# A change to a kernel

A Trainium2 kernel in raw Bass. Each change is traced through the code before it is run; then its result is given, and at the end why.

## The inputs

From the reference program:

~~~python
kernel_name = 'mk_gnn_preln_d1_gnn_r8_b2c915'
_drawn_inputs = setup_inputs
def setup_inputs(seed: int=0):
    np.random.seed(seed)
    _w = jnp.asarray
    def _rec_inputs():
        import jax
        import jax.numpy as jnp
        _gk = jax.random.key(seed)
        x = -0.000202 + 1 * jax.random.normal(jax.random.fold_in(_gk, 1), (6250, 128), jnp.float32)
        src = jax.random.randint(jax.random.fold_in(_gk, 2), (100000,), 0, 6250, jnp.int32)
        dst = jax.random.randint(jax.random.fold_in(_gk, 3), (100000,), 0, 6250, jnp.int32)
        _o = jnp.argsort(dst, stable=True)
        src = src[_o]
        dst = dst[_o]
        edge_attr_128 = 9.41057e-06 + 1 * jax.random.normal(jax.random.fold_in(_gk, 11), (100000, 128), jnp.float32)
        return (x, src, dst, edge_attr_128)
    x, src, dst, edge_attr_128 = _rec_inputs()
    def _L0_gnn_setup():
        import jax, jax.numpy as jnp
        import numpy as np
        ALPHA = 0.2
        N_NODES = 6250
        N_EDGES = 200000
        IN_F = 128
        OUT_F = 128
        key = jax.random.key(seed)
        k1, k2, k3, k4, k5 = jax.random.split(key, 5)
        x = jax.random.normal(k1, (N_NODES, IN_F), dtype=jnp.float32)
        edge = jax.random.randint(k2, (2, N_EDGES), 0, N_NODES, dtype=jnp.int64)
        edge_embed = jax.random.normal(k3, (N_EDGES, OUT_F), dtype=jnp.float32)
        a = jax.random.normal(k4, (OUT_F, IN_F + OUT_F), dtype=jnp.float32) * (1.414 * np.sqrt(2.0 / (OUT_F + IN_F + OUT_F)))
        a_2 = jax.random.normal(k5, (1, OUT_F), dtype=jnp.float32) * (1.414 * np.sqrt(2.0 / (1 + OUT_F)))
        return {'x': x, 'edge': edge, 'edge_embed': edge_embed, 'a': a, 'a_2': a_2}
    _L0_gnn_all = _L0_gnn_setup()
    _L0_gnn_in = {k: v for k, v in _L0_gnn_all.items() if k in ('a', 'a_2')}
    del _L0_gnn_all
    return {'x': x, 'src': src, 'dst': dst, 'edge_attr_128': edge_attr_128, 'L0_gnn_a': _L0_gnn_in['a'], 'L0_gnn_a_2': _L0_gnn_in['a_2']}
def setup_inputs(seed=0):
    import zlib
    import numpy as np
    out = dict(_drawn_inputs(seed))
    spreads = {}
    factors = {}
    for name, (base, spread) in spreads.items():
        noise = np.random.default_rng([zlib.crc32(name.encode()), seed]).standard_normal(out[name].shape)
        drawn = base * np.exp(spread * noise) if base else spread * noise
        out[name] = jnp.asarray(drawn.astype(out[name].dtype))
    for name, factor in factors.items():
        out[name] = (out[name] * factor).astype(out[name].dtype)
    return out
~~~

## The kernel

This version passes the check below. Parts that the changes do not touch are left out, as marked.

~~~python
from contextlib import ExitStack
import numpy as np
import concourse.bass as bass
from concourse import mybir
ALU = mybir.AluOpType
ACT = mybir.ActivationFunctionType
F32 = mybir.dt.float32
BF16 = mybir.dt.bfloat16
I16 = mybir.dt.int16
I32 = mybir.dt.int32
U32 = mybir.dt.uint32
AX_X = mybir.AxisListType.X
ENGINE = mybir.EngineType
P = 128
NODES, EDGES, FEAT = 6250, 100000, 128
EPS = 1e-5
SLOPE = 0.2
TINY = 1e-12
WINDOWS = -(-NODES // P)
BUCKETS = WINDOWS + 1
LAST_ROWS = NODES - (WINDOWS - 1) * P
COLS = EDGES // P
TAIL = EDGES - COLS * P
GT = 8
RG = 7
RT = GT * RG
ROUNDS = -(-(COLS + 1) // RT)
TILES = ROUNDS * RT
GROUPS = ROUNDS * RG
LAST_FULL = COLS - (GROUPS - 1) * GT
CHUNKS = [7, 14, 34, 26, 12, 5]
assert sum(CHUNKS) == GROUPS and RT >= BUCKETS - 1
FIRST_GROUP = [sum(CHUNKS[:c]) for c in range(len(CHUNKS))]
END_GROUP = [sum(CHUNKS[:c + 1]) for c in range(len(CHUNKS))]
NSTEPS = [n + RG for n in CHUNKS]
FIRST_STEP = [sum(NSTEPS[:c]) for c in range(len(CHUNKS))]
STEPS = sum(NSTEPS)
UNITS = STEPS // RG
MAXT = max(CHUNKS) * GT
FULL = len(CHUNKS) - 2
STEP_MASK = (1 << 18) - GT * P
assert STEPS * GT * P <= STEP_MASK and STEPS % RG == 0
SLOTS = 2 * RG
ROW = FEAT + 4
PROB, PLACE = FEAT, FEAT + 1
SPAN = 9
RING = 56
ROWS = 64
SHIFT = 14
EXACT = 1 << 23
NW = 3
FIN_UNITS = -(-WINDOWS // NW)
ADD_LAG = 2
BACKS = RG
PER_BANK = 3
X_PART = 12
LAST_TILES = COLS + 1 - (GROUPS - 1) * GT
NO_CHECK = "the table's entries are clamped on chip"
FETCH = 5
AHEAD = 3
LEAD = RG - 2
PLACE_BUFS = 4
BLOCKS = -(-TILES // P)
PLAN = [
    ("stats",), ("hots", 0), ("dots", 0, 12), ("count", 0), ("dots", 12, 17), ("base", 0), ("dots", 17, WINDOWS), ("nodes",),
    ("feed", 0, 1), ("feed", 1, 5, "hots", 1), ("base", 1), ("feed", 6, 1), ("feed", 7, 6, "self"), ("table", 0),
    ("feed", 13, 7, "hots", 2), ("base", 2), ("feed", 20, 1), ("pairs", 0, 0, 14, 21, 4), ("feed", 29, 4), ("table", 1),
    ("pairs", 1, 0, 21, 33, 4), ("feed", 45, 2), ("feed", 47, 7, "hots", 3), ("base", 3), ("feed", 54, 1), ("table", 2), ("feed", 55, 11),
    ("pairs", 2, 0, 28, 66, 3), ("feed", 78, 2, "hots", 4), ("base", 4), ("feed", 80, 1), ("table", 3),
    ("pairs", 2, 28, 35, 81, 3), ("pairs", 2, 35, 41, 84, 2), ("feed", 86, 2), ("table", 4), ("feed", 88, 3, "hots", 5), ("base", 5),
    ("feed", 91, 1), ("table", 5), ("pairs", 3, 0, 14, 92, 1), ("pairs", 3, 14, 28, 94, 2), ("pairs", 3, 28, 33, 98, 0),
    ("pairs", 4, 0, 19, 98, 0), ("pairs", 5, 0, 12, 98, 0),
]
def ring_slot(g):
    return (g + SHIFT) % RING
def chunk_of(g):
    return max(c for c in range(len(CHUNKS)) if FIRST_GROUP[c] <= g)
def reads_before(g):
    n = 1
    for what, *at in PLAN:
        if what == "feed" and at[2:3] == ["hots"]:
            n += sum(at[0] + j < g for j in range(at[1]))
    return n
def parts_to(c):
    return sum(next((at[1] for what, *at in PLAN if what == "feed" and at[2:] == ["hots", d]), 1) for d in range(c))
def run_feeds(engine, g0, n, feed_group):
    hi = g0 + n - 1
    assert not any(g0 < g <= hi for g in FIRST_GROUP)
    if g0 < RG:
        for g in range(g0, hi):
            feed_group(g, chunk_of(g0))
    elif n > 2:
        with engine.Fori(g0, hi) as g:
            feed_group(g, chunk_of(g0))
    elif n == 2:
        feed_group(g0, chunk_of(g0))
    feed_group(hi, chunk_of(hi + 1))
def share(total, part, parts):
    return range(total * part // parts, total * (part + 1) // parts)
def stretches(c, s0, s1, g0, per):
    whole = (s1 - s0) // RG
    cuts = {0, whole}
    for r in range(whole):
        a, b = s0 + RG * r, s0 + RG * (r + 1)
        ends = b + FETCH > NSTEPS[c] or (c == 0 and a == 0) or c >= FULL
        if ends or any(per and g0 + per * r < g <= g0 + per * (r + 1) for g in [*FIRST_GROUP, GROUPS]):
            cuts |= {r, r + 1}
    cuts = sorted(cuts)
    return list(zip(cuts, cuts[1:])), whole
def run_pairs(engine, c, s0, s1, g0, per, step):
    after = {(j + 1) * RG // per - 1: j for j in range(per)}
    runs, whole = stretches(c, s0, s1, g0, per)
    for lo, hi in runs:
        def body(r):
            for j in range(RG):
                at = FIRST_STEP[c] + s0 + j
                which = s0 + RG * r + j, at % RG, r + at // RG, j < RG - 1
                if j in after:
                    step(c, *which, g0 + per * r + after[j], chunk_of(g0 + per * lo + after[j] + 1))
                else:
                    step(c, *which, None, None)
        if hi - lo == 1:
            body(lo)
        else:
            with engine.Fori(lo, hi) as r:
                body(r)
    left = s1 - s0 - RG * whole
    if left:
        after = {(j + 1) * left // per - 1: j for j in range(per)} if whole == 0 else {}
        for j in range(left):
            at = FIRST_STEP[c] + s0 + RG * whole + j
            which = s0 + RG * whole + j, at % RG, at // RG, j < left - 1
            g = g0 + after[j] if j in after else None
            step(c, *which, g, None if g is None else chunk_of(g + 1))
def dve_hots(c):
    return 6 if c >= FULL else 4
def hot_buffer(k):
    return 2 if k == RG - 1 else k % 2
def gnn_kernel(nc, x, src, edge_attr, a, a_2, out):
    ctx = ExitStack()
    with ctx:
        def sb(name, shape, dt):
            return ctx.enter_context(nc.sbuf_tensor(name, shape, dt))
        def sem(name):
            return ctx.enter_context(nc.semaphore(name))
        ordered = nc.dram_tensor("ordered_rows", [STEPS * GT * P, ROW], F32, kind="Internal").ap()
        self_part = nc.dram_tensor("self_part", [P, WINDOWS * ROW], F32, kind="Internal").ap()
        places = nc.dram_tensor("places", [TILES, P], BF16, kind="Internal").ap()
        feed = sb("feed", [P, SLOTS * GT * ROW], F32)
        back = sb("back", [P, BACKS * GT * ROW], F32)
        acc = sb("acc", [P, (BUCKETS + SPAN - 1) * ROW], F32)
        table = sb("table", [65, STEPS * GT], I32)
        hots = sb("hots", [P, 3 * GT, P], F32)
        place_rows = sb("place_rows", [P, PLACE_BUFS, GT * P], BF16)
# ... lines 155 to 158 left out
        bucket = sb("bucket", [P, TILES], BF16)
        dest = sb("dest", [P, SLOTS * GT], I32)
        junk = sb("junk", [P, GT, P], BF16)
        chosen = sb("chosen", [P, GT, BUCKETS + 1], F32)
# ... lines 163 to 209 left out
        FIN_SLOTS = -(-2 * WINDOWS * FEAT // (GT * BUCKETS))
        LAST_OVER = max(g for g in range(GROUPS) if ring_slot(g) < FIN_SLOTS)
# ... lines 212 to 216 left out
        placeT = hots[:, 20:24, :].bitcast(BF16).rearrange("p c f -> p (c f)")[:, 0:BLOCKS * P]
        stats = feed[:, (SLOTS * GT - 3) * ROW:(SLOTS * GT - 3) * ROW + 6 * WINDOWS]
        psum = ctx.enter_context(nc.psum_tensor("psum", [P, 8 * 512], F32))
        psum_sets = psum[:, 0:6 * 512].rearrange("p (s b f) -> p s b f", s=2, b=3)
        SCORES = 6
        SPARE, FIRST_TILE = 400, 504
        PIECE = 13 * GT
        CONSTS, EDGE_W, NUMBERS, LANES, ZERO = 7, 0, FEAT, 192, 192 + P
        assert FEAT + BUCKETS <= LANES
        assert SPARE >= GT * BUCKETS and SPARE + PIECE <= FIRST_TILE and SPARE + 2 * BUCKETS <= FIRST_TILE and MAXT // GT < ROWS
        def pair_pieces(c):
            npairs = NSTEPS[c] * GT
            return [(lo, min(npairs, lo + PIECE)) for lo in range(0, npairs, PIECE)]
        def pieces_to(c):
            return sum(len(pair_pieces(d)) for d in range(c))
        def bank(b, lo, n, rows=P):
            return psum[0:rows, b * 512 + lo:b * 512 + lo + n]
        names = """a_loaded src_loaded pool_set released landed fed vec hots_made totals_done totals_read rows_known sums_done tiles_done bases_done rank_ready rank_picked rank_summed row_bits dest_done
            place16_done first_done started_done pairs_done table_done place_made placeT_done placeT_copied place_stored
            weights_step weights_copied consts_done stats_done mean_done var_done std_done
            self_done self_copied self_saved parts_done acc_zero
            edge_dots place_hot_done chosen_done extra_set piece_read zed_done node_scores leaky_done prob_done tagged
            dve_hot apart_done act_hot step_done rest_cleared relu_done dots_done first_rows selfT_done selfT_copied self_scaled pool_added rest_zero acc_done inv_done scaledT_done scaledT_copied
            out_ready self_added result_done final_loaded kept_done stored""".split()
        (a_loaded, src_loaded, pool_set, released, landed, fed, vec, hots_made, totals_done, totals_read, rows_known, sums_done, tiles_done, bases_done, rank_ready, rank_picked, rank_summed, row_bits, dest_done,
         place16_done, first_done, started_done, pairs_done, table_done, place_made, placeT_done, placeT_copied, place_stored,
         weights_step, weights_copied, consts_done, stats_done, mean_done, var_done, std_done,
         self_done, self_copied, self_saved, parts_done, acc_zero,
         edge_dots, place_hot_done, chosen_done, extra_set, piece_read, zed_done, node_scores, leaky_done, prob_done, tagged,
         dve_hot, apart_done, act_hot, step_done, rest_cleared, relu_done, dots_done, first_rows, selfT_done, selfT_copied, self_scaled, pool_added, rest_zero, acc_done, inv_done, scaledT_done, scaledT_copied,
         out_ready, self_added, result_done, final_loaded, kept_done, stored) = (sem(n) for n in names)
        x_sem = [sem(f"x{n}") for n in range((WINDOWS - 1) // X_PART + 1)]
        load_sem = [sem(f"load{k}") for k in range(RG)]
        place_sem = [sem(f"place{k}") for k in range(RG)]
        filled = [sem(f"filled{c}") for c in range(len(CHUNKS))]
        scattered = [sem(f"scattered{k}") for k in range(RG)]
        back_sem = [sem(f"back{k}") for k in range(RG)]
        feed_g = feed[:, :].rearrange("p (g r) -> p g r", r=GT * ROW)
        back_g = back[:, :].rearrange("p (g r) -> p g r", r=GT * ROW)
        edge_cols = edge_attr[0:COLS * P, :].rearrange("(p t) f -> p t f", t=COLS)
        ordered_g = ordered.rearrange("(g p u) r -> g p (u r)", p=P, u=GT)
        acc_w = acc[:, :].rearrange("p (w r) -> p w r", r=ROW)
        node_terms = back[:, 0:WINDOWS * FEAT // 2].bitcast(BF16).rearrange("p (w f) -> p w f", f=FEAT)
        fin_x = ring[:, 0:2 * WINDOWS * FEAT].bitcast(F32).rearrange("p (w f) -> p w f", f=FEAT)
        own_rows = feed[:, 0:WINDOWS * FEAT].rearrange("p (w f) -> p w f", f=FEAT)
        assert WINDOWS * FEAT <= RG * GT * ROW and ROUNDS % 2 == 0
        last_T = hots[:, 0:2 * NW, :].rearrange("p (s k) f -> p s k f", s=2)
        def x_windows(dst):
            whole = x[0:(WINDOWS - 1) * P, :].rearrange("(w p) f -> p w f", p=P)
            parts = [(dst[:, w:w + X_PART, 0:FEAT], whole[:, w:w + X_PART, :]) for w in range(0, WINDOWS - 1, X_PART)]
            return parts + [(dst[0:LAST_ROWS, WINDOWS - 1, 0:FEAT], x[(WINDOWS - 1) * P:NODES, :])]
        PRODUCT, ADD = 32, 64
        LAST_WIN, LAST_OUT = (BUCKETS - 1) * ROW, 5 * 512 + (PER_BANK - 1) * (FEAT + 1)
        def load_values(engine, S, what, n, most):
            _, vals = nc.values_load_multi_w_load_instructions(
                table[what:what + 1, bass.ds(S * GT, n)], engines=[engine],
                min_val=0, max_val=most, skip_runtime_bounds_check_because=NO_CHECK)
            return [nc.s_assert_within(v, 0, most, skip_runtime_bounds_check_because=NO_CHECK) for v in vals]
        LAST = len(CHUNKS) - 1
        FINAL_LOADS = (WINDOWS - 1) // X_PART + 1 + 1
        FULL_STEP = FIRST_STEP[FULL]
        def aparts(c, S):
            return (S - FIRST_STEP[c]) * (GT - dve_hots(c)) + sum(NSTEPS[d] * (GT - dve_hots(d)) for d in range(c))
        def scatters(k, c):
            return GT * -(-(END_GROUP[c] - k) // RG) - (GT - LAST_TILES if c == LAST and k == RG - 1 else 0)
        def row_tags(slot):
            return feed_g[:, bass.ds(slot, 1), :].rearrange("p g (u r) -> p (g u) r", r=ROW)
        FILL_AHEAD, HEAD_FILLS = 8, 2
        fill_chunk = [max(c for c in range(len(CHUNKS)) if FIRST_STEP[c] <= RG * u) for u in range(UNITS)]
        fill_at = {(0, 3): 2, (0, 5): 3, (0, 6): 4, (1, 1): 5, (1, 3): 6, (1, 5): 7, (2, 0): 8, (2, 2): 9, (2, 4): 10}
        assert fill_chunk[HEAD_FILLS] == 1 and list(fill_at.values()) == list(range(HEAD_FILLS, 3 + FILL_AHEAD))
        for u in range(3 + FILL_AHEAD, UNITS):
            assert RG * (u - FILL_AHEAD) <= FIRST_GROUP[fill_chunk[u]] and u - FILL_AHEAD < ROUNDS - 2
        block = ctx.enter_context(nc.Block())
        @block.sync
        def _(sp):
            def load(g, slot, k):
                sp.dma_start(row_tags(slot)[:, :, 0:FEAT], edge_cols[:, bass.ds(g * GT, GT), :])\
                  .then_inc(load_sem[k], 16)
            def load_places(g, k):
                rows = places[bass.ds(g * GT, GT), :].rearrange("(a t) p -> a (t p)", a=1)
                sp.dma_start(place_rows[:, bass.ds(g % PLACE_BUFS, 1), :].rearrange("p a n -> p (a n)"),
                             rows.to_broadcast([P, GT * P])).then_inc(place_sem[k], 16)
            sp.dma_start(src_row[:, 0:COLS], src[0:COLS * P].rearrange("(p t) -> p t", t=COLS)).then_inc(src_loaded, 16)
            sp.wait_ge(pool_set, 1)
            sp.dma_start(src_row[0:TAIL, COLS:COLS + 1],
                         src[COLS * P:EDGES].rearrange("(p t) -> p t", t=1)).then_inc(src_loaded, 16)
            for n, (dst, part) in enumerate(x_windows(acc_w)):
                if dst.shape[0] < P:
                    sp.wait_ge(pool_set, 3)
                sp.dma_start(dst, part).then_inc(x_sem[n], 16)
            def fill(r, c):
                sp.dma_start(ordered_g[bass.ds(r * RG, RG), :, :].rearrange("g p r -> p g r"),
                             empty[:, :, :].to_broadcast([P, RG, GT * ROW])).then_inc(filled[c], 16)
            load(0, 0, 0)
# ... lines 312 to 315 left out
            def announce(r, k):
                sp.wait_ge(load_sem[k], 16 * (r + 1))
                sp.wait_ge(place_sem[k], 16 * (r + 1))
                sp.sem_inc(landed, 1)
            def next_places(r, k):
                sp.wait_ge(place_hot_done, r * RG + k + AHEAD - PLACE_BUFS + 1)
                load_places(r * RG + k + AHEAD, (k + AHEAD) % RG)
            announce(0, 0)
            load_places(AHEAD, AHEAD)
            announce(0, 1)
            for k in range(2, RG):
                load(k, k, k)
            load(RG, RG, 0)
            for g in range(1, RG + LEAD):
                if g + 1 < RG + LEAD:
                    announce((g + 1) // RG, (g + 1) % RG)
                next_places(g // RG, g % RG)
                if g < RG:
                    load(RG + g, RG + g, g)
            def pass_ahead(r, k):
                r, k = r + (k + LEAD) // RG, (k + LEAD) % RG
                announce(r, k)
                if not isinstance(r, int) or r * RG + k + AHEAD < GROUPS:
                    next_places(r, k)
            def later_round(r):
                for k in range(RG):
                    if not isinstance(r, int):
                        if k == 0:
                            fill(r + FILL_AHEAD, c)
                    elif (r, k) in fill_at:
                        fill(fill_at[r, k], fill_chunk[fill_at[r, k]])
                    elif k == 0 and 3 <= r < UNITS - FILL_AHEAD:
                        fill(r + FILL_AHEAD, fill_chunk[r + FILL_AHEAD])
                    sp.wait_ge(scattered[k], 16 * GT * r)
                    load((r + 1) * RG + k, ((r + 1) % 2) * RG + k, k)
                    pass_ahead(r, k)
            for r in range(1, 3):
                later_round(r)
            for c in [*range(1, len(CHUNKS)), None]:
                rounds = [r for r in range(3, ROUNDS - 2) if (fill_chunk + [None] * FILL_AHEAD)[r + FILL_AHEAD] == c]
                if len(rounds) < 3 or c is None:
                    for r in rounds:
                        later_round(r)
                else:
                    with sp.Fori(rounds[0], rounds[-1] + 1) as r:
                        later_round(r)
            sp.wait_ge(leaky_done, LAST_OVER + 1)
            sp.wait_ge(dest_done, LAST_OVER + 1)
            for dst, part in x_windows(fin_x):
                sp.dma_start(dst, part).then_inc(final_loaded, 16)
            own = self_part.rearrange("p (w r) -> p w r", r=ROW)
            r = ROUNDS - 2
            for k in range(RG):
                sp.wait_ge(scattered[k], 16 * GT * r)
                slot = ((r + 1) % 2) * RG + k
                if k < RG - 1:
                    load((r + 1) * RG + k, slot, k)
                else:
                    last = feed_g[:, slot, :].rearrange("p (u r) -> p u r", r=ROW)
                    sp.dma_start(last[:, 0:LAST_FULL, 0:FEAT],
                                 edge_cols[:, COLS - LAST_FULL:COLS, :]).then_inc(load_sem[k], 16)
                    sp.wait_ge(load_sem[k], 16 * (r + 2))
                    sp.dma_start(last[0:TAIL, LAST_FULL, 0:FEAT], edge_attr[COLS * P:EDGES, :]).then_inc(load_sem[k], 16)
                    sp.wait_ge(load_sem[k], 16 * (r + 3))
                pass_ahead(r, k)
            for k in range(LEAD, RG):
                announce(ROUNDS - 1, k)
            def start_chunk(c):
                for k in range(RG):
                    sp.wait_ge(scattered[k], 16 * scatters(k, c))
                for S in range(FIRST_STEP[c], FIRST_STEP[c] + FETCH):
                    k = S % RG
                    sp.wait_ge(step_done, S - RG + 1)
                    sp.dma_start(back_g[:, k:k + 1, :], ordered_g[bass.ds(S, 1), :, :].rearrange("g p r -> p g r")).then_inc(back_sem[k], 16)
            start_chunk(LAST - 1)
            sp.wait_ge(self_saved, 16)
            sp.dma_start(own_rows, own[:, :, 0:FEAT]).then_inc(final_loaded, 16)
            start_chunk(LAST)
            out_w = out[0:(WINDOWS - 1) * P, :].rearrange("(w p) f -> p w f", p=P)
            for i in range(WINDOWS // RG):
                sp.wait_ge(result_done, RG * (i + 1))
                n = RG if i < WINDOWS // RG - 1 else RG - 1
                sp.dma_start(out_w[:, RG * i:RG * i + n, :], fin_x[:, RG * i:RG * i + n, :]).then_inc(stored, 16)
            sp.dma_start(out[(WINDOWS - 1) * P:NODES, :], fin_x[0:LAST_ROWS, WINDOWS - 1, :]).then_inc(stored, 16)
            sp.wait_ge(stored, 16 * (WINDOWS // RG + 1))
        @block.gpsimd
        def _(pool):
            pool.memset(src_row[:, COLS:TILES], WINDOWS * P).then_inc(pool_set, 1)
            pool.memset(acc_w[:, :, FEAT:ROW], 0.0).then_inc(pool_set, 1)
            pool.memset(acc_w[:, WINDOWS - 1, 0:FEAT], 0.0).then_inc(pool_set, 1)
# ... lines 406 to 432 left out
            pool.iota(psum_set[:, (MAXT + RT) // (2 * GT) * 2 * GT:], [[3 * 512, (GT + (MAXT + RT) % (2 * GT)) // GT], [0, GT]],
                      base=0, channel_multiplier=0, allow_small_or_imprecise_dtypes=True).then_inc(pool_set, 1)
            tags = feed[:, :].rearrange("p (n r) -> p n r", r=ROW)
            pool.memset(tags[:, :, FEAT:ROW], 0.0).then_inc(pool_set, 1)
            pool.iota(lanes[:, :], [[1, P]], base=0, channel_multiplier=0,
# ... lines 438 to 444 left out
            pool.affine_select(out=earlier[:, :], in_=earlier[:, :], compare_op=ALU.is_gt, fill=0.0, base=0,
                               pattern=[[1, ROWS]], channel_multiplier=-1).then_inc(extra_set, 1)
            pool.wait_ge(extra_set, 5)
            pool.affine_select(out=pick[:, :], in_=pick[:, :], compare_op=ALU.not_equal, fill=1.0, base=1 - ROWS,
                               pattern=[[0, ROWS]], channel_multiplier=1).then_inc(extra_set, 1)
            def scatter_round(r, parity):
                for k in range(RG):
                    slot = parity * RG + k
                    first = isinstance(r, int) and r == 0 and k == 0
                    if not first:
                        pool.wait_ge(fed, r * RG + k + 1)
                    if not isinstance(r, int) or r > 0:
                        pool.wait_ge(scattered[k], r * (16 * GT))
                    if isinstance(r, int) and r * RG + k in FIRST_GROUP:
                        of = FIRST_GROUP.index(r * RG + k)
                        pool.wait_ge(filled[of], 16 * fill_chunk.count(of))
                    pool.sem_inc(released, 1)
                    for u in range(LAST_TILES if isinstance(r, int) and r == ROUNDS - 1 and k == RG - 1 else GT):
                        n = slot * GT + u
                        if first and u < GT - 1:
                            pool.wait_ge(first_rows, u + 1)
                        elif first:
                            pool.wait_ge(fed, 1)
                        pool.indirect_dma_start(
                            out=ordered, out_offset=bass.IndirectOffsetOnAxis(ap=dest[:, n:n + 1], axis=0),
                            in_=feed[:, n * ROW:(n + 1) * ROW], in_offset=None,
                        ).then_inc(scattered[k], 16)
            r = 0
            while r < ROUNDS:
                run = 0
                while r + run < ROUNDS - 1 and not any(RG * (r + run) <= g < RG * (r + run + 1) for g in FIRST_GROUP):
                    run += 1
                if r % 2 == 0 and run >= 4:
                    with pool.Fori(r // 2, (r + run) // 2) as i:
                        scatter_round(2 * i, 0)
                        scatter_round(2 * i + 1, 1)
                    r += run // 2 * 2
                else:
                    scatter_round(r, r % 2)
                    r += 1
            pool.wait_ge(final_loaded, 16 * FINAL_LOADS)
            for n in range(1, FIN_UNITS, 2):
                at = slice(NW * n, NW * n + NW)
                pool.wait_ge(self_scaled, n // 2 * NW + NW)
                pool.tensor_tensor(fin_x[:, at, :], fin_x[:, at, :], own_rows[:, at, :], ALU.add).then_inc(pool_added, 1)
        @block.scalar
        def _(act):
# ... lines 492 to 515 left out
            def fill(r):
                act.dma_start(ordered_g[r * RG:(r + 1) * RG, :, :].rearrange("g p r -> p g r"),
                              empty[:, :, :].to_broadcast([P, RG, GT * ROW])).then_inc(filled[fill_chunk[r]], 16)
            for r in range(HEAD_FILLS):
                fill(r)
            def node_relu():
                act.wait_ge(var_done, 1)
                act.activation(rstd[:, :], moments[:, :, 1], ACT.Sqrt, bias=eps_col[:, :]).then_inc(std_done, 1)
                for w in range(WINDOWS):
                    act.activation(acc[:, w * ROW:w * ROW + FEAT], acc[:, w * ROW:w * ROW + FEAT], ACT.Relu,
                                   bias=moments[:, w, 0:1]).then_inc(relu_done, 1)
            def windows_of(n):
                return slice(NW * n, min(WINDOWS, NW * n + NW))
            def save(n):
                at = windows_of(n)
                act.wait_ge(self_done, n + 1)
                act.copy(acc_w[:, at, 0:FEAT], bank(2 + n % 2, 0, (at.stop - at.start) * P).rearrange("p (k f) -> p k f", f=P))\
                   .then_inc(self_copied, 1)
# ... lines 534 to 548 left out
            def scale_rows(g):
                tags = row_tags(g % SLOTS)
                act.wait_ge(leaky_done, g + 1)
                act.activation(tags[:, :, PROB], leaky[:, bass.ds(g % 2, 1), :].rearrange("p a t -> p (a t)"),
                               ACT.Exp, scale=-1.0).then_inc(prob_done, 1)
                act.activation(tags[:, :, PLACE], place16[:, bass.ds(g * GT, GT)], ACT.Copy).then_inc(tagged, 1)
                act.wait_ge(dest_done, g + 1)
                act.wait_ge(prob_done, g + 1)
                for u in range(GT):
                    emb = tags[:, u, 0:FEAT]
                    last = act.activation(emb, emb, ACT.Copy, scale=tags[:, u, PROB:PROB + 1])
                    if isinstance(g, int) and g == 0 and u < GT - 1:
                        last.then_inc(first_rows, 1)
                last.then_inc(fed, 1)
            def feed_group(g, c):
                if not isinstance(g, int) or g > 0:
                    scale_rows(g - 1)
                if isinstance(g, int) and g == GROUPS - 1:
                    scale_rows(g)
                if isinstance(g, int) and (0, g) in fill_at:
                    fill(fill_at[0, g])
            def read_back(S, k):
                act.dma_start(back_g[:, k:k + 1, :],
                              ordered_g[bass.ds(S, 1), :, :].rearrange("g p r -> p g r")).then_inc(back_sem[k], 16)
            def start_chunk(c):
                if 0 < c < LAST - 1:
                    act.wait_ge(step_done, FIRST_STEP[c] - RG + FETCH)
                for q in range(RG):
                    act.wait_ge(scattered[q], 16 * scatters(q, c))
                if c < LAST - 1:
                    for S in range(FIRST_STEP[c], FIRST_STEP[c] + FETCH):
                        read_back(S, S % RG)
            def step(c, s, k, turn):
                S = FIRST_STEP[c] + s
                if not isinstance(S, int) or S >= 2:
                    act.wait_ge(step_done, S - 1)
                if not isinstance(s, int) or s + FETCH < NSTEPS[c]:
                    read_back(S + FETCH, (k + FETCH) % RG)
                act.wait_ge(back_sem[k], 16 * (turn + 1))
                if isinstance(S, int) and S == 0:
                    act.wait_ge(self_saved, 16)
                if not isinstance(S, int) or S > 0:
                    act.wait_ge(act_hot, S)
                tags = back_g[:, k, :].rearrange("p (u r) -> p u r", r=ROW)
# ... lines 593 to 605 left out
            def paired(c, s, k, turn, more, g, of):
                step(c, s, k, turn)
                if g is not None:
                    feed_group(g, of)
            for what, *at in PLAN:
                if what == "stats":
                    node_relu()
                elif what == "feed" and len(at) > 2:
                    for j in range(at[1]):
                        feed_group(at[0] + j, None)
                        for n in share(FIN_UNITS, j, at[1]) if at[2] == "self" else ():
                            self_unit(n)
                elif what == "feed":
                    run_feeds(act, *at[:2], feed_group)
                elif what == "pairs":
                    if at[1] == 0:
                        start_chunk(at[0])
# ... lines 623 to 635 left out
        def _(pe):
# ... lines 637 to 651 left out
            def hots_of(g, u, n):
                return hots_ring[:, bass.ds(ring_slot(g), 1), u * BUCKETS:(u + n) * BUCKETS]
            def totals(c, part, parts, g=None):
                if g is not None:
                    pe.wait_ge(rank_picked, g + 1)
                todo = share(CHUNKS[c], part, parts)
                for n in todo:
                    pe.wait_ge(hots_made, FIRST_GROUP[c] + n + 1)
                    last = pe.matmul(bank(SCORES, 0, GT * BUCKETS, ROWS), slide[:, ROWS - n:2 * ROWS - n],
                                     hots_of(FIRST_GROUP[c] + n, 0, GT).rearrange("p a n -> p (a n)"),
                                     start=n == todo[0], stop=n == todo[-1])
                last.then_inc(totals_done, 1)
            def base_sums(c):
                pe.wait_ge(rows_known, parts_to(c + 1))
                if c == 0:
                    pe.wait_ge(extra_set, 6)
                n = CHUNKS[c]
                pe.matmul(bank(SCORES, SPARE, BUCKETS, n), earlier[0:n, 0:n], group_rows[0:n, :], start=True, stop=True)
                pe.matmul(bank(SCORES, SPARE + BUCKETS, BUCKETS, n), every[0:n, 0:n], group_rows[0:n, :], start=True, stop=True)                  .then_inc(sums_done, 1)
            def block_ranks(g, c):
                if isinstance(g, int) and g == FIRST_GROUP[c]:
                    pe.wait_ge(bases_done, c + 1)
                if not isinstance(g, int) or g > 0:
                    pe.wait_ge(chosen_done, g)
                group = pick[:, bass.ds(g - FIRST_GROUP[c], 1)].to_broadcast([ROWS, P])
                for part in range(2):
                    pe.matmul(bank(SCORES, 0, GT * BUCKETS), group,
# ... lines 679 to 685 left out
            def table_sums(c):
                pe.wait_ge(bases_done, c + 1)
                pe.matmul(bank(SCORES, FIRST_TILE, 1, BUCKETS), tiles_before[0:1, c % 2, :], ident[0:1, 0:1], start=True, stop=True)\
                  .then_inc(first_done, 1)
                pe.wait_ge(started_done, c + 1)
                for n, (lo, hi) in enumerate(pair_pieces(c)):
                    if n > 0:
                        pe.wait_ge(piece_read, pieces_to(c) + n)
                    pe.matmul(bank(SCORES, SPARE, hi - lo, 65), ones_bf[0:BUCKETS, 0:65], started[:, lo:hi],
                              start=True, stop=True).then_inc(pairs_done, 1)
            def self_product(n):
                pe.wait_ge(selfT_copied, n + 1)
                if n >= 2:
                    pe.wait_ge(self_copied, n - 1)
                for k in range(min(WINDOWS, NW * n + NW) - NW * n):
                    last = pe.matmul(bank(2 + n % 2, k * P, P), last_T[:, n % 2, k, :], A1w[:, :], start=True, stop=True)
                last.then_inc(self_done, 1)
            def self_unit(n):
                if n == 0:
                    pe.wait_ge(relu_done, WINDOWS)
                if n >= 2:
                    pe.wait_ge(selfT_copied, n - 1)
                for k, w in enumerate(range(NW * n, min(WINDOWS, NW * n + NW))):
                    last = pe.transpose(bank(n % 2, k * P, P), acc_w[:, w, 0:FEAT], ident[:, :])
                last.then_inc(selfT_done, 1)
                if n > 0:
                    self_product(n - 1)
                if n == FIN_UNITS - 1:
                    self_product(n)
            def look_up(g):
                pe.wait_ge(place_hot_done, g + 1)
                pe.wait_ge(rank_picked, g + 1)
                if isinstance(g, int):
                    pe.wait_ge(totals_read, reads_before(g))
                for u in range(GT):
                    for part in range(3):
                        last = pe.matmul(bank(SCORES, u * BUCKETS, BUCKETS), place_hot[:, u * P:(u + 1) * P],
                                         score_parts[:, part, :], start=part == 0, stop=part == 2)
                last.then_inc(node_scores, 1)
            def feed_group(g, c, sort=None):
                if not isinstance(g, int) or g < GROUPS - 1:
                    block_ranks(g + 1, c)
                    if sort is not None:
                        totals(*sort, g + 1)
                    look_up(g + 1)
            ahead = []
            def step(c, s, k, turn, more, g, of):
                S = FIRST_STEP[c] + s
                if g is not None and (not isinstance(g, int) or g < GROUPS - 1):
                    block_ranks(g + 1, of)
                outs = ahead.pop() if ahead else load_values(ENGINE.PE, S, PRODUCT, GT, LAST_OUT)
                if not isinstance(S, int) or S >= 2:
                    pe.wait_ge(acc_done, S - 1)
                if isinstance(S, int) and S == 0:
                    pe.wait_ge(rest_zero, 1)
                pe.matmul(psum_sets[:, bass.ds(S % 2, 1), 0, 0:PER_BANK * (FEAT + 1)], zeros[:, 0:P], zeros[:, :],
                          start=True, stop=False, skip_group_check=True)
                for u in range(GT):
# ... lines 744 to 759 left out
            for what, *at in PLAN:
# ... lines 761 to 780 left out
                elif what == "pairs":
                    if at[1] == 0:
                        pe.wait_ge(table_done, at[0] + 1)
                    run_pairs(pe, *at, step)
            pe.wait_ge(acc_done, STEPS)
            def last_products(n):
                pe.wait_ge(scaledT_copied, n + 1)
                if n >= 2:
                    pe.wait_ge(result_done, NW * (n - 1))
                for k in range(min(WINDOWS, NW * n + NW) - NW * n):
                    last = pe.matmul(bank(2 + n % 2, k * P, P), last_T[:, n % 2, k, :], A2T[:, :], start=True, stop=True)
                last.then_inc(out_ready, 1)
# ... lines 793 to 802 left out
        def _(dve):
            made = [0]
            def done(ins):
                made[0] += 1
                ins.then_inc(vec, 1)
                dve.wait_ge(vec, made[0])
# ... lines 809 to 814 left out
            def make_hots(g, n):
                shape = [P, n * GT, BUCKETS]
                dve.tensor_tensor(hots_ring[:, ring_slot(g):ring_slot(g) + n, :].rearrange("p g (t w) -> p (g t) w", w=BUCKETS),
                                  bank(CONSTS, NUMBERS, BUCKETS).rearrange("p (a w) -> p a w", a=1).to_broadcast(shape),
                                  bucket[:, g * GT:(g + n) * GT].rearrange("p (t a) -> p t a", a=1).to_broadcast(shape),
                                  ALU.is_equal).then_inc(hots_made, n)
            def add_totals(c, part):
                n = parts_to(c) + part + 1
                dve.wait_ge(totals_done, n)
                rows = group_rows if part == 0 else more_rows
                dve.tensor_reduce(rows[:, :], bank(SCORES, 0, GT * BUCKETS, ROWS).rearrange("p (u b) -> p b u", u=GT),
                                  axis=AX_X, op=ALU.add).then_inc(totals_read, 1)
                dve.wait_ge(totals_read, n)
                if part == 0:
                    dve.sem_inc(rows_known, 1)
                else:
                    dve.tensor_tensor(group_rows[:, :], group_rows[:, :], more_rows[:, :], ALU.add).then_inc(rows_known, 1)
# ... lines 832 to 849 left out
            def table_chunk(c):
# ... lines 851 to 859 left out
                for n, (lo, hi) in enumerate(pair_pieces(c)):
                    dve.wait_ge(pairs_done, pieces_to(c) + n + 1)
                    dve.tensor_scalar(win[:, lo:hi], bank(SCORES, SPARE, hi - lo, 65), -1.0, None, ALU.add).then_inc(piece_read, 1)
                dve.wait_ge(piece_read, pieces_to(c + 1))
                s0 = FIRST_STEP[c]
# ... lines 865 to 868 left out
                done(dve.tensor_tensor(passed, steps, steps[:, :, 0:1].to_broadcast([65, npairs // GT, GT]), ALU.subtract))
                dve.tensor_scalar(adds[:, :, 0], steps[ADD:ADD + 1, :, 0], row, None, ALU.mult).then_inc(vec, 1)
                dve.tensor_scalar(adds[:, :, 1], passed[ADD:ADD + 1, :, GT - 1], row, None, ALU.mult).then_inc(vec, 1)
                dve.tensor_scalar(wrap, since, float(PER_BANK), float(512 - PER_BANK * wide), ALU.is_ge, ALU.mult)\
                   .then_inc(vec, 1)
# ... lines 874 to 883 left out
            def node_stats():
# ... lines 885 to 900 left out
                dve.scalar_tensor_tensor(out=var, in0=var, scalar=1.0 / FEAT, in1=half_gap, op0=ALU.mult,
                                         op1=ALU.add).then_inc(var_done, 1)
            def node_dots(lo, hi):
                dve.wait_ge(weights_copied, 4)
                for w in range(lo, hi):
                    dve.wait_ge(relu_done, w + 1)
                    dve.scalar_tensor_tensor(out=node_terms[:, w, :], in0=acc[:, w * ROW:w * ROW + FEAT], scalar=1.0,
                                             in1=node_w[:, :], op0=ALU.mult, op1=ALU.mult,
                                             accum_out=score[:, w:w + 1]).then_inc(dots_done, 1)
            def nodes():
                dve.wait_ge(std_done, 1)
                done(dve.reciprocal(rstd[:, :], rstd[:, :]))
                dve.wait_ge(dots_done, WINDOWS)
                full, rest = score[:, :], score_rest[:, 0:WINDOWS]
                done(dve.tensor_tensor(full, full, rstd[:, :], ALU.mult))
                done(dve.tensor_copy(score_parts[:, 0, 0:WINDOWS], full))
                done(dve.tensor_tensor(rest, full, score_parts[:, 0, 0:WINDOWS], ALU.subtract))
                done(dve.tensor_copy(score_parts[:, 1, 0:WINDOWS], rest))
                done(dve.tensor_tensor(rest, rest, score_parts[:, 1, 0:WINDOWS], ALU.subtract))
                dve.tensor_copy(score_parts[:, 2, 0:WINDOWS], rest).then_inc(parts_done, 1)
# ... lines 921 to 939 left out
            def start_places(g):
                dve.wait_ge(landed, g + 1)
                dve.tensor_scalar(place_hot[:, :], place_rows[:, bass.ds(g % PLACE_BUFS, 1), :].rearrange("p a n -> p (a n)"),
                                  lane[:, :], None, ALU.is_equal).then_inc(place_hot_done, 1)
            def pick_ranks(g):
                dve.wait_ge(rank_ready, g + 1)
                dve.tensor_tensor(row_parts[:, :, :], bank(SCORES, 0, GT * BUCKETS).rearrange("p (t w) -> p t w", w=BUCKETS),
                                  hots_ring[:, bass.ds(ring_slot(g), 1), :].rearrange("p a (t w) -> p (a t) w", w=BUCKETS),
                                  ALU.mult).then_inc(rank_picked, 1)
            def edge_dot(g, u):
                dve.scalar_tensor_tensor(out=junk[:, u, :],
                                         in0=feed[:, bass.ds(((g % SLOTS) * GT + u) * ROW, FEAT)],
                                         scalar=1.0, in1=bank(CONSTS, EDGE_W, FEAT), op0=ALU.mult, op1=ALU.mult,
                                         accum_out=chosen[:, u, BUCKETS:BUCKETS + 1]).then_inc(edge_dots, 1)
            def start_group(g, todo=(), c=None, part=None):
                start_places(g)
                for u in range(GT):
                    if u == GT // 2:
                        for h in todo:
                            make_hots(h, 1)
                        pick_ranks(g)
                    edge_dot(g, u)
                    rank_rows(g, u)
                    if todo and u == GT - 2:
                        add_totals(c, part)
# ... lines 965 to 982 left out
            def feed_group(g, c):
                end_group(g)
                if not isinstance(g, int) or g < GROUPS - 1:
                    start_group(g + 1)
            def feed_and_make(g0, n, c):
                for j in range(n):
                    todo = [FIRST_GROUP[c] + i for i in share(CHUNKS[c], j, n)]
                    end_group(g0 + j)
                    start_group(g0 + j + 1, todo, c, j)
# ... lines 992 to 996 left out
                def wait():
                    dve.wait_ge(step_done, S + 1)
                    if not isinstance(S, int) or S > 0:
                        dve.wait_ge(acc_done, S)
# ... lines 1001 to 1012 left out
            def add_back(S):
                if isinstance(S, int) and S >= FULL_STEP:
                    add_step(S, load_values(ENGINE.DVE, S, ADD, 1, LAST_WIN)[0], None)
                else:
                    add_step(S, *load_values(ENGINE.DVE, S, ADD, 2, LAST_WIN))
            def step(c, s, k, turn, more, g, of):
                S = FIRST_STEP[c] + s
# ... lines 1020 to 1066 left out
            for S in range(STEPS - ADD_LAG, STEPS):
                add_back(S)
            dve.wait_ge(acc_done, STEPS)
            total = acc_w[:, 0:WINDOWS, PROB]
            done(dve.tensor_scalar(denom[:, :], total, 0.0, TINY, ALU.is_equal, ALU.mult))
# ... lines 1072 to 1078 left out
            def add_self(n):
                for w in range(NW * n, min(WINDOWS, NW * n + NW)):
                    dve.scalar_tensor_tensor(out=fin_x[:, w, :], in0=own_rows[:, w, :], scalar=kept[:, w:w + 1],
                                             in1=fin_x[:, w, :], op0=ALU.mult, op1=ALU.add).then_inc(self_added, 1)
            def result(n):
                dve.wait_ge(out_ready, n + 1)
                for k, w in enumerate(range(NW * n, min(WINDOWS, NW * n + NW))):
                    if n % 2:
                        dve.wait_ge(pool_added, n // 2 + 1)
                    else:
                        dve.wait_ge(self_added, w - NW * (n // 2) + 1)
                    dve.scalar_tensor_tensor(out=fin_x[:, w, :], in0=bank(2 + n % 2, k * P, P), scalar=inv[:, w:w + 1],
                                             in1=fin_x[:, w, :], op0=ALU.mult, op1=ALU.add).then_inc(result_done, 1)
# ... lines 1092 to 1097 left out
_INS = [("x", F32), ("src", I32), ("edge_attr_128", F32), ("L0_gnn_a", F32), ("L0_gnn_a_2", F32)]
def kernel(x, src, dst, edge_attr_128, L0_gnn_a, L0_gnn_a_2):
# ... lines 1100 to 1104 left out
    for name, dt in _INS:
        arr = np.ascontiguousarray(given[name])
        arrays[f"in_{name}"] = arr
        args.append(nc.dram_tensor(f"in_{name}", arr.shape, dt, kind="ExternalInput").ap())
    args.append(nc.dram_tensor("out_0", (NODES, FEAT), F32, kind="ExternalOutput").ap())
# ... lines 1110 to 1113 left out
~~~

## The check

Each version is built for the chip and then run in the instruction-level simulator with its race detector on. The run must end, and the outputs must be finite and agree with the reference within bounds. A version can fail by a data race, a semaphore race, a deadlock, NaN or inf, wrong values, a read of memory that it has not written, or a refusal by the build. The simulator fills memory that was never written with NaN and refuses most reads of bytes that still belong to an earlier tile. The race detector takes semaphore waits and drains, with what follows from them, as order. Queue order serves between TensorE's matmuls and transposes, except in the row-tile case below; on another engine it does not order a compute instruction's write after an earlier compute instruction's read, whatever the distance. It also counts as data races, when nothing orders them, two engines on one PSUM bank and 32-partition quadrant, reads included; two matmuls from different row tiles of one tiling mode into one bank and quadrant; and two Pool instructions in which different Q7 cores both read or both write the same 16 partitions, the cores being counted from each operand's start partition. A wait on an engine's compute instruction covers its earlier compute instructions. Most reads of SBUF or PSUM bytes last written under another tensor's name are refused, padding included.

## Change 1, to the kernel above

~~~diff
--- before.py
+++ after.py
@@ -61,6 +61,8 @@
 LEAD = RG - 2
 PLACE_BUFS = 4
 BLOCKS = -(-TILES // P)
+ROW_TILES = {23: 18, 37: 32, 55: 50, 69: 64, 86: 77, 93: None}
+ROW_U, BATCH = GT - 1, 8
 PLAN = [
     ("stats",), ("hots", 0), ("dots", 0, 12), ("count", 0), ("dots", 12, 17), ("base", 0), ("dots", 17, WINDOWS), ("nodes",),
     ("feed", 0, 1), ("feed", 1, 5, "hots", 1), ("base", 1), ("feed", 6, 1), ("feed", 7, 6, "self"), ("table", 0),
@@ -248,6 +250,8 @@
         x_sem = [sem(f"x{n}") for n in range((WINDOWS - 1) // X_PART + 1)]
         load_sem = [sem(f"load{k}") for k in range(RG)]
         place_sem = [sem(f"place{k}") for k in range(RG)]
+        row_dest = sem("row_dest")
+        row_sem = {g: sem(f"rows{g}") for g in ROW_TILES}
         filled = [sem(f"filled{c}") for c in range(len(CHUNKS))]
         scattered = [sem(f"scattered{k}") for k in range(RG)]
         back_sem = [sem(f"back{k}") for k in range(RG)]
@@ -278,7 +282,9 @@
         def aparts(c, S):
             return (S - FIRST_STEP[c]) * (GT - dve_hots(c)) + sum(NSTEPS[d] * (GT - dve_hots(d)) for d in range(c))
         def scatters(k, c):
-            return GT * -(-(END_GROUP[c] - k) // RG) - (GT - LAST_TILES if c == LAST and k == RG - 1 else 0)
+            return scatters_in(k, -(-(END_GROUP[c] - k) // RG)) - (GT - LAST_TILES if c == LAST and k == RG - 1 else 0)
+        def scatters_in(k, rounds):
+            return GT * rounds - sum(g % RG == k and g // RG < rounds for g in ROW_TILES)
         def row_tags(slot):
             return feed_g[:, bass.ds(slot, 1), :].rearrange("p g (u r) -> p (g u) r", r=ROW)
         FILL_AHEAD, HEAD_FILLS = 8, 2
@@ -332,6 +338,31 @@
                 next_places(g // RG, g % RG)
                 if g < RG:
                     load(RG + g, RG + g, g)
+            def fetch_places(g):
+                sp.wait_ge(fed, g + 1)
+                at = (g % SLOTS) * GT + ROW_U
+                sp.dma_start(table[0:1, 0:P], dest[:, at:at + 1]).then_inc(row_dest, 16)
+                sp.wait_ge(row_dest, 16 * (list(ROW_TILES).index(g) + 1))
+            def rows_out(g, lo, hi):
+                at = ((g % SLOTS) * GT + ROW_U) * ROW
+                for b in range(lo, hi):
+                    _, rows = nc.values_load_multi_w_load_instructions(
+                        table[0:1, b * BATCH:(b + 1) * BATCH], engines=[ENGINE.SP],
+                        min_val=0, max_val=STEPS * GT * P - 1, skip_runtime_bounds_check_because=NO_CHECK)
+                    for j, row in enumerate(rows):
+                        p = b * BATCH + j
+                        row = nc.s_assert_within(row, 0, STEPS * GT * P - 1, skip_runtime_bounds_check_because=NO_CHECK)
+                        sp.dma_start(ordered[bass.ds(row, 1), :], feed[p:p + 1, at:at + ROW]).then_inc(row_sem[g], 16)
+            def some_rows(i):
+                for g, first in ROW_TILES.items():
+                    if first is not None and i == first:
+                        fetch_places(g)
+                    elif first is not None and first < i <= first + 13:
+                        batches = share(P // BATCH, i - first - 1, 13)
+                        rows_out(g, batches.start, batches.stop)
+            def slot_free(g):
+                if g - SLOTS in ROW_TILES:
+                    sp.wait_ge(row_sem[g - SLOTS], 16 * P)
             def pass_ahead(r, k):
                 r, k = r + (k + LEAD) // RG, (k + LEAD) % RG
                 announce(r, k)
@@ -346,19 +377,17 @@
                         fill(fill_at[r, k], fill_chunk[fill_at[r, k]])
                     elif k == 0 and 3 <= r < UNITS - FILL_AHEAD:
                         fill(r + FILL_AHEAD, fill_chunk[r + FILL_AHEAD])
-                    sp.wait_ge(scattered[k], 16 * GT * r)
+                    sp.wait_ge(scattered[k], 16 * scatters_in(k, r))
+                    slot_free((r + 1) * RG + k)
                     load((r + 1) * RG + k, ((r + 1) % 2) * RG + k, k)
                     pass_ahead(r, k)
+                    some_rows((r - 1) * RG + k)
             for r in range(1, 3):
                 later_round(r)
             for c in [*range(1, len(CHUNKS)), None]:
                 rounds = [r for r in range(3, ROUNDS - 2) if (fill_chunk + [None] * FILL_AHEAD)[r + FILL_AHEAD] == c]
-                if len(rounds) < 3 or c is None:
-                    for r in rounds:
-                        later_round(r)
-                else:
-                    with sp.Fori(rounds[0], rounds[-1] + 1) as r:
-                        later_round(r)
+                for r in rounds:
+                    later_round(r)
             sp.wait_ge(leaky_done, LAST_OVER + 1)
             sp.wait_ge(dest_done, LAST_OVER + 1)
             for dst, part in x_windows(fin_x):
@@ -366,8 +395,9 @@
             own = self_part.rearrange("p (w r) -> p w r", r=ROW)
             r = ROUNDS - 2
             for k in range(RG):
-                sp.wait_ge(scattered[k], 16 * GT * r)
+                sp.wait_ge(scattered[k], 16 * scatters_in(k, r))
                 slot = ((r + 1) % 2) * RG + k
+                slot_free((r + 1) * RG + k)
                 if k < RG - 1:
                     load((r + 1) * RG + k, slot, k)
                 else:
@@ -378,18 +408,27 @@
                     sp.dma_start(last[0:TAIL, LAST_FULL, 0:FEAT], edge_attr[COLS * P:EDGES, :]).then_inc(load_sem[k], 16)
                     sp.wait_ge(load_sem[k], 16 * (r + 3))
                 pass_ahead(r, k)
+                some_rows((r - 1) * RG + k)
             for k in range(LEAD, RG):
                 announce(ROUNDS - 1, k)
             def start_chunk(c):
                 for k in range(RG):
                     sp.wait_ge(scattered[k], 16 * scatters(k, c))
+                for g in ROW_TILES:
+                    if FIRST_GROUP[c] <= g < END_GROUP[c]:
+                        sp.wait_ge(row_sem[g], 16 * P)
                 for S in range(FIRST_STEP[c], FIRST_STEP[c] + FETCH):
                     k = S % RG
                     sp.wait_ge(step_done, S - RG + 1)
                     sp.dma_start(back_g[:, k:k + 1, :], ordered_g[bass.ds(S, 1), :, :].rearrange("g p r -> p g r")).then_inc(back_sem[k], 16)
+            done = share(P // BATCH, (ROUNDS - 2) * RG - 1 - ROW_TILES[86], 13)
+            rows_out(86, done.start, P // BATCH)
+            fetch_places(93)
+            rows_out(93, 0, 9)
             start_chunk(LAST - 1)
             sp.wait_ge(self_saved, 16)
             sp.dma_start(own_rows, own[:, :, 0:FEAT]).then_inc(final_loaded, 16)
+            rows_out(93, 9, P // BATCH)
             start_chunk(LAST)
             out_w = out[0:(WINDOWS - 1) * P, :].rearrange("(w p) f -> p w f", p=P)
             for i in range(WINDOWS // RG):
@@ -454,12 +493,14 @@
                     if not first:
                         pool.wait_ge(fed, r * RG + k + 1)
                     if not isinstance(r, int) or r > 0:
-                        pool.wait_ge(scattered[k], r * (16 * GT))
+                        pool.wait_ge(scattered[k], 16 * scatters_in(k, r))
                     if isinstance(r, int) and r * RG + k in FIRST_GROUP:
                         of = FIRST_GROUP.index(r * RG + k)
                         pool.wait_ge(filled[of], 16 * fill_chunk.count(of))
                     pool.sem_inc(released, 1)
                     for u in range(LAST_TILES if isinstance(r, int) and r == ROUNDS - 1 and k == RG - 1 else GT):
+                        if u == ROW_U and isinstance(r, int) and r * RG + k in ROW_TILES:
+                            continue
                         n = slot * GT + u
                         if first and u < GT - 1:
                             pool.wait_ge(first_rows, u + 1)
@@ -474,7 +515,7 @@
                 run = 0
                 while r + run < ROUNDS - 1 and not any(RG * (r + run) <= g < RG * (r + run + 1) for g in FIRST_GROUP):
                     run += 1
-                if r % 2 == 0 and run >= 4:
+                if r % 2 == 0 and run >= 4 and not any(RG * r <= g < RG * (r + run) for g in ROW_TILES):
                     with pool.Fori(r // 2, (r + run) // 2) as i:
                         scatter_round(2 * i, 0)
                         scatter_round(2 * i + 1, 1)
@@ -575,6 +616,9 @@
                     act.wait_ge(step_done, FIRST_STEP[c] - RG + FETCH)
                 for q in range(RG):
                     act.wait_ge(scattered[q], 16 * scatters(q, c))
+                for g in ROW_TILES:
+                    if FIRST_GROUP[c] <= g < END_GROUP[c]:
+                        act.wait_ge(row_sem[g], 16 * P)
                 if c < LAST - 1:
                     for S in range(FIRST_STEP[c], FIRST_STEP[c] + FETCH):
                         read_back(S, S % RG)
~~~

### Trace

1. The hunks, in the order of the diff.
- Constants: `ROW_TILES` (group → trip number or `None`), `ROW_U = 7`, `BATCH = 8`.
- Semaphores: `row_dest`, and one `row_sem[g]` for each of 23, 37, 55, 69, 86, 93.
- `scatters` is rebuilt on a new `scatters_in(k, rounds)`, which subtracts one per row tile.
- Sync queue: `fetch_places` (copies one column of `dest` into row 0 of `table`), `rows_out` (one DMA per row, `feed` → `ordered`), `some_rows`, `slot_free`.
- `later_round`: new scattered count, `slot_free` before `load`, `some_rows` at the end; the `Fori` becomes a Python loop.
- Round `ROUNDS - 2`: the same additions.
- Sync `start_chunk`, and a tail that flushes groups 86 and 93.
- Pool: new scattered count, tile 7 skipped in row groups, no `Fori` over a stretch with a row group.
- Activation `start_chunk`: waits on `row_sem` for the chunk's row groups.

2. Constants by hand. COLS = 781, RG = 7, GT = 8, RT = 56, ROUNDS = 14, GROUPS = 98, SLOTS = 14. FIRST_GROUP = 0, 7, 21, 55, 81, 93. FIRST_STEP = 0, 14, 35, 76, 109, 128, and STEPS = 140. The row groups as (round, k): 23 = (3,2), 37 = (5,2), 55 = (7,6), 69 = (9,6), 86 = (12,2), 93 = (13,2).

3. Do the scattered counts match the pool's increments? Pool skips `u == ROW_U` only for the listed groups, so such a group gives 7 × 16 rather than 8 × 16. `scatters_in(2, 4)` counts rounds 0 to 3 of k = 2: 32 − 1 = 31 (group 23). Pool issues 8 + 8 + 8 + 7 = 31. For the last chunk at k = 2, rounds = ceil((98−2)/7) = 14, giving 112 − 4 (23, 37, 86, 93) = 108, which is what Pool issues. At k = 6, the 2 missing tiles of group 97 are still taken off. The counts agree.

4. Does the pool's `Fori` run with a symbolic round that contains a row group? The new test excludes any stretch that holds one, and such stretches are emitted one round at a time with an integer r, after which the scan resumes. Inside a symbolic round `scatters_in(k, r)` would compare `g // RG < rounds` with a loop register. Runs of at least 4 rounds without a chunk start: round 3 is in chunk 2 (first group 21 is in round 3, so round 3 itself is not in a run). From round 4, rounds 4, 5 and 6 are free and round 7 holds group 55, so run = 3. From round 8, rounds 8, 9, 10 are free and round 11 holds 81. No run reaches 4, so no pool `Fori` is emitted and every r is an integer.

5. On Sync, is r always an integer for the dictionary tests in `some_rows` and `slot_free`? `for r in rounds: later_round(r)` replaces the `Fori`, so yes. Rounds run 3 … 11: `fill_chunk[11..15]` is 3 and `[16..18]` is 4, `[19]` is 5, each r once and in order. The branch `k == 0 and 3 <= r < UNITS - FILL_AHEAD` (20 − 8 = 12) still makes fills 11 to 19. Closed by that range.

6. Fetch of group 23. `some_rows((r - 1) * RG + k)` gives i = 18 at r = 3, k = 4. `fetch_places(23)` does `sp.wait_ge(fed, 24)`. By then Sync has announced group r·7 + k + 5 = 30, and `fed` for group 23 comes from `scale_rows(23)` on the activation queue in `feed_group(24)`. Groups up to 30 are landed, so this wait can be met. `scale_rows` waits `dest_done` g + 1 first, so column 9·8 + 7 = 79 of `dest` is ready when `fed` reaches 24. This wait is sound.

7. The fetch itself: `sp.dma_start(table[0:1, 0:P], dest[:, at:at + 1])`, a [1, 128] destination with a [128, 1] source, both 128 int32. Whether the builder takes the different shapes is not shown, and the Trainium skill does not say. Whether `table_chunk` also writes row 0 of `table` is not shown; those lines are partly left out, so a clash with DVE's writes to columns 112 to 127 (chunk 1's first steps) cannot be settled. The register loads then follow `row_dest` ≥ 16, which is the full count.

8. Rows of group 23, trip by trip. The code is `elif first is not None and first < i <= first + 13`, with `share(P // BATCH, i - first - 1, 13)`, P // BATCH = 16.
- i = 19: part 0, batches 0 to 16·1//13 = 1, so batch 0.
- i = 20: stop 32//13 = 2, batch 1.
- i = 21: stop 48//13 = 3, batch 2.
- i = 22: stop 64//13 = 4, batch 3.
- i = 31: part 12, stop 16, the last batches.
So after i = 22, 4 batches are issued: 32 rows, and `row_sem[23]` can be at most 32 × 16 = 512.

9. When is the slot of group 23 reloaded? Group 23 is in slot 23 % 14 = 9. `later_round(r)` calls `slot_free((r + 1) * RG + k)`, and `(r + 1)*7 + k` − 14 = (r − 1)·7 + k, the very i that `some_rows` uses. So `slot_free` for row group 23 comes at i = 23: r = 4, k = 2, group 37, slot (5 % 2)·7 + 2 = 9. The test `g - SLOTS in ROW_TILES` is 23 in `ROW_TILES`, true, and the line is `sp.wait_ge(row_sem[23], 16 * P)`, that is 2048.

10. Can 2048 be reached there? The sole increment of `row_sem[g]` is in `rows_out`, `sp.dma_start(ordered[...]...).then_inc(row_sem[g], 16)`, on the same Sync queue. Batches 4 to 15 of group 23 are emitted in `some_rows(23)` through `some_rows(31)`, all after this wait in program order; `some_rows(23)` itself stands after `slot_free`, `load` and `pass_ahead` of the same trip. No other engine touches `row_sem[23]` except activation's `start_chunk`, which waits. The semaphore stops at 512 and Sync waits for ever.

11. Could the reading be off by a round, so that the wait comes after i = 31? First trip: r = 1, k = 0 loads group 14 into slot 0, after group 0's scatter (`scatters_in(0, 1)` = 8), and i = 0. So i is exactly the group whose slot is being refilled, and 23 is refilled at i = 23. The same collision would follow for 37 (fetch at 32, refill at 37), 55 (50, 55) and 69 (64, 69). Only 86 and 93 are never refilled, since groups 100 and 107 do not exist.

12. What follows from Sync stopping: group 37 is never loaded, and `announce` stops after group 34 (i = 22 announces 22 + 12). DVE's `start_places(35)` waits `landed` 36 for ever; activation and Pool dry up after it. `stored` never reaches its count. The run cannot end.

13. The remaining places, briefly. The tail for 86: main trips issue parts 0 to 5 (i = 78 to 83), and `done` is `share(16, 83 − 77 = 6, 13)`, starting at 96//13 = 7, so batches 7 to 15 follow without a gap. The fetch of 93 overwrites row 0 only after those loads are issued on the same queue; the data order of a register load against a later DMA is not reached. Activation's `start_chunk(2)` waits for 23 and 37, which would starve as well.

14. Weighing. The hang of step 10 is certain on every schedule, because one queue waits for increments that it issues itself later. Possible earlier outcomes are a refusal of the [128, 1] to [1, 128] copy, or a race on row 0 of `table` in unseen lines; neither is shown by printed code. The forecast is a deadlock at Sync's `slot_free(37)`, with `row_sem[23]` stuck at 512 of 2048.

Verdict before the run: it deadlocks (chance of passing: 3 in 100).

### Result

The version deadlocked.

~~~text
DeadlockException: Deadlock detected!
simulate(): machine quiescent with 6 timeline(s) still parked — deadlock:
  Core 0: SP waits for an instruction of its own.
  The program has branches, so an instruction said to be still to come may never run.
  Core 0: SP is stuck at I-540 (DMACopy, kernel.py:300): rows23 (Sem193) is 512 and must be >= 2048. SP I-567 (DMACopy, kernel.py:355) would add 16, but comes 5 instructions after this wait, on the same engine; 95 more instructions would add to it.
  Core 0: ACT is stuck at I-31805 (FusedRegOps, just before kernel.py:612): step_done (Sem153) is 17 and must be >= 18. PE I-15253 (Matmult, kernel.py:798) adds 1 on each pass of its loop, and PE is stuck in that loop at I-15504; 97 more instructions would add to it.
  Core 0: PE is stuck at I-15504 (EventSemaphore, just before kernel.py:766): place_hot_done (Sem141) is 35 and must be >= 36. DVE I-25660 (TensorScalarPtr, kernel.py:986) adds 1 on each pass of its loop, and DVE is stuck in that loop at I-25898; 41 more instructions would add to it.
  Core 0: DVE is stuck at I-25898 (TensorScalarPtr, kernel.py:986): landed (Sem104) is 35 and must be >= 36. SP I-543 (EventSemaphore, just before kernel.py:304) would add 1, but comes 1 instruction after I-540, where SP is stuck; 62 more instructions would add to it.
  Core 0: PL is stuck at I-7296 (EventSemaphore, just before kernel.py:509): fed (Sem105) is 35 and must be >= 36. ACT I-10008 (Activation, kernel.py:600) adds 1 on each pass of its loop, and ACT is stuck in that loop at I-31805; 43 more instructions would add to it.
~~~

## Trying a fix

Step 10 names it: I-540 is the wait for `rows23` >= 2048, stuck at 512 after trips 19 to 22. All sixteen batches must precede trip 23, likewise for 37, 55 and 69. The fetch also gets its chunk's `filled` wait, as Pool has.

~~~diff
--- before.py
+++ after.py
@@ -341,4 +341,5 @@
             def fetch_places(g):
                 sp.wait_ge(fed, g + 1)
+                sp.wait_ge(filled[chunk_of(g)], 16 * fill_chunk.count(chunk_of(g)))
                 at = (g % SLOTS) * GT + ROW_U
                 sp.dma_start(table[0:1, 0:P], dest[:, at:at + 1]).then_inc(row_dest, 16)
@@ -356,8 +357,9 @@
             def some_rows(i):
                 for g, first in ROW_TILES.items():
+                    trips = 2 if g + SLOTS < GROUPS else 13
                     if first is not None and i == first:
                         fetch_places(g)
-                    elif first is not None and first < i <= first + 13:
-                        batches = share(P // BATCH, i - first - 1, 13)
+                    elif first is not None and first < i <= first + trips:
+                        batches = share(P // BATCH, i - first - 1, trips)
                         rows_out(g, batches.start, batches.stop)
             def slot_free(g):
~~~

Two trips of eight batches issue all 128 rows before each refill, so 2048 is reachable; 86 keeps thirteen trips and its tail. Every awaited fill is already issued. Group 23's register loads end before `landed` reaches 34, hence before `table_chunk(1)` on DVE. The remaining risk is row 0 of `table`, rewritten for 93 straight after the loads for 86, and faults that the deadlock hid. Passing is likelier than not. Chance of passing: 66 in 100.

The patched version passed the check.

The patched version passed the check (it was not run on a chip), so every row semaphore reached its count. The two-trip window cures the fault and gives up the thirteen-trip spread for 23, 37, 55 and 69. The added `filled` wait matches Pool's, and no run tested it alone. Among the printed lines Sync has no other wait on `filled` before the first rows of 23, 55, 86 and 93, in change 1 as in the patch. The forecast's ordering before `table_chunk(1)` leans on left-out DVE lines.

## Why change 1 failed

The rule comes from the code and the message: a wait must not stand before increments that it needs and that only its own in-order instruction stream issues. Before the change, Sync's wait ahead of a reload was on `scattered[k]`, which Pool raises from its own queue, so Sync could stand still while the count grew. The change put the row copies on the waiting queue itself. A chip would hang too; the Trainium skill's page on debugging hangs lists unsatisfiable semaphore waits as a cause (not run).

The trace in hindsight. Steps 8 to 10 decided it, and they hold. Step 12's chain also holds: the announcements stop after group 34. Step 11's other collisions (37, 55, 69) were never met in the failing run, since group 23 stops it first. Step 7 left two points open: whether the builder takes the column-to-row copy, and the use of row 0 of `table`, because `table_chunk` is partly left out. The failing run already shows that the copy builds. The patched version keeps both the copy and row 0, and the check accepts them there, with group 23's rows now sent in trips 19 and 20.

To carry over. When a queue waits for increments that only it issues, check that the last one needed comes before the wait in its program order. For a copy spread over later trips of the loop that also refills its source slot, compare the place of its last increment with that of the refill wait.
